# A change to a kernel

A Trainium2 kernel in raw Bass. Each change is traced through the code before it is run; then its result is given, and at the end why.

## The inputs

From the reference program:

~~~python
kernel_name = 'mk_gps_d1_gnn_r8_5b1157'
~~~

The reference program's inputs, by name, type and shape:

~~~text
x: float32 [1250, 768]
src: int32 [40000]
dst: int32 [40000]
edge_type_3: int32 [40000]
L0_gnn_W1: float32 [3, 768, 768]
L0_gnn_q1: float32 [768, 4]
L0_gnn_k1: float32 [768, 4]
L0_gnn_b1: float32 [768]
L0_gnn_W2: float32 [3, 768, 768]
L0_gnn_q2: float32 [768, 1]
L0_gnn_k2: float32 [768, 1]
L0_gnn_b2: float32 [768]
L0_mix_W_qkv: float32 [768, 2304]
L0_mix_b_qkv: float32 [2304]
L0_mix_W_out: float32 [768, 768]
L0_mix_b_out: float32 [768]
L0_ffn_weight_t: int8 [768, 768]
L0_ffn_bias: float32 [768]
~~~

## The kernel

This version passes the check below. Parts that the changes do not touch are left out, as marked.

~~~python
from contextlib import ExitStack
import concourse.bass as bass
from concourse import mybir
F32 = mybir.dt.float32
F16 = mybir.dt.float16
BF16 = mybir.dt.bfloat16
I32 = mybir.dt.int32
I8 = mybir.dt.int8
U16 = mybir.dt.uint16
ALU = mybir.AluOpType
ACT = mybir.ActivationFunctionType
AX = mybir.AxisListType
ds = bass.ds
P = 128
N = 1250
D = 768
E = 40000
R = 3
# ... lines 19 to 21 left out
NB = -(-N // P)
NPAD = NB * P
# ... lines 24 to 74 left out
def build(nc, x, src, dst, et, W1, q1, k1, b1, W2, q2, k2, b2, Wqkv, bqkv, Wo, bo, wf, bf, W1t, W2t, out):
    ctx = ExitStack()
    with ctx:
        def sem(name):
            return ctx.enter_context(nc.semaphore(name))
        base = 16512
        used = [base]
        def keep(name, shape, dt, size):
            n = size
            for s in shape[1:]:
                n *= s
            t = nc.alloc_sbuf_tensor_at(name, shape, dt, offset=used[0])
            used[0] += -(-n // 32) * 32
            return t
        def place(name, shape, dt, offset):
            return nc.alloc_sbuf_tensor_at(name, shape, dt, offset=base + KEEP + -(-offset // 32) * 32)
        ident = keep("ident", [P, P], F32, 4)
        ident16 = keep("ident16", [P, P], F16, 2)
        identb = keep("identb", [P, P], BF16, 2)
        pat = keep("pat", [P, QN], U16, 2)
        iota_l = keep("iota_l", [P, P], F16, 2)
        neg_w = keep("neg_w", [P, NWN], F32, 4)
        kcol = keep("kcol", [P, NB, 2 * R * H], F32, 4)
# ... lines 98 to 105 stand in the diff
        fmv = keep("fmv", [P, NDB, 2], F32, 4)
        frstd = keep("frstd", [P, NDB, 1], F32, 4)
        tick = keep("tick", [P, 2], F32, 4)
        ones = keep("ones", [P, P], F32, 4)
        tabrow = keep("tabrow", [1, NTAB], I32, 4)
        wqk_hi = keep("wqk_hi", [P, K6, 2 * R * H], F16, 2)
        wqk_lo = keep("wqk_lo", [P, K6, 2 * R * H], F16, 2)
        wqk2_hi = keep("wqk2_hi", [P, K6, 2 * R], F16, 2)
        wqk2_lo = keep("wqk2_lo", [P, K6, 2 * R], F16, 2)
        codeT = keep("codeT", [P, NTP], F32, 4)
        sloT = keep("sloT", [P, NTP], F32, 4)
        zrow = keep("zrow", [P, 8], F16, 2)
        bcol = keep("bcol", [P, K6], F32, 4)
        bres = keep("bres", [P, K6], F32, 4)
        bsplit = keep("bsplit", [P, 3, K6], BF16, 2)
        ocol = keep("ocol", [P, K6], F32, 4)
        o2col = keep("o2col", [P, K6], F32, 4)
        osplit = keep("osplit", [P, 3, K6], BF16, 2)
        bq1 = keep("bq1", [P, K6], F32, 4)
        nbq = keep("nbq", [P, K6], F32, 4)
        bone = keep("bone", [2 * 3, P], BF16, 2)
        assert used[0] <= base + KEEP, used
        xt_hi = place("xt_hi", [P, K6, NPAD], F16, 0)
        xt_lo = place("xt_lo", [P, K6, NPAD], F16, 15360)
        wst = [place(f"wst{j}", [P, K6, CW], F32, 30720 + 9216 * j) for j in range(2)]
        w_hi = [place(f"w_hi{j}", [P, K6, CW], F16, 49152 + 4608 * j) for j in range(2)]
        w_lo = [place(f"w_lo{j}", [P, K6, CW], F16, 58368 + 4608 * j) for j in range(2)]
        X = place("X", [P, NB, D], F32, 67584)
# ... lines 134 to 139 stand in the diff
        yt_hi = place("yt_hi", [P, K6, NPAD], F16, 159984)
        yt_lo = place("yt_lo", [P, K6, NPAD], F16, 159984 + 15360)
        q_m = [place(f"q_m{j}", [P, RG], F32, 70656 + 1280 * j) for j in range(NRG)]
        kvd = place("kvd", [P, K6, AW], F32, 134144)
# ... lines 144 to 236 left out
        ps = ctx.enter_context(nc.psum_tensor("ps", [P, 8, 512], F32))
# ... lines 238 to 255 left out
        def sub(t, i):
            v = t[:, ds(i, 1)]
# ... lines 258 to 260 left out
            return v.rearrange(f"p o {' '.join(names)} -> p (o {names[0]}) {' '.join(names[1:])}")
        consts_done = sem("consts_done")
        x_in = [sem(f"x_in{p}") for p in range(NB // 2)]
        bias_in = sem("bias_in")
        st_done = sem("st_done")
# ... lines 266 to 271 stand in the diff
        tl_done = sem("tl_done")
        w_in = [sem(f"w_in{j}") for j in range(2)]
        w_hi_done = sem("w_hi_done")
        w_lo_done = sem("w_lo_done")
        g_done = sem("g_done")
# ... lines 277 to 314 left out
        tab_io = sem("tab_io")
# ... lines 316 to 319 left out
        pat_done = sem("pat_done")
# ... lines 321 to 409 left out
        def store_window(sp, w, stage, u):
            sp.wait_ge(ct_ev, w + 2)
            sp.dma_start(ct_d[:, ds(w, 1), :].rearrange("p o n -> p (o n)"), stage[u][:, :]).then_inc(ct_out[u], 16)
# ... lines 413 to 483 left out
        def _(sp):
            for p in range(NB // 2 - 1):
                sp.dma_start(X[:, 2 * p:2 * p + 2, :], x[2 * p * P:(2 * p + 2) * P, :].rearrange("(b p) d -> p b d", p=P)).then_inc(x_in[p], 16)
            sp.dma_start(X[:, NB - 2, :], x[(NB - 2) * P:(NB - 1) * P, :]).then_inc(x_in[NB // 2 - 1], 16)
            sp.wait_ge(consts_done, 1)
            sp.dma_start(X[0:TAIL, NB - 1, :], x[(NB - 1) * P:N, :]).then_inc(x_in[NB // 2 - 1], 16)
# ... lines 490 to 504 left out
            sp.dma_start(tab_d.rearrange("o w -> w o"), tabi[:, :]).then_inc(tab_io, 16)
            sp.wait_ge(tab_io, 16)
            sp.dma_start(tabrow[:, :], tab_d[:, :]).then_inc(tab_io, 16)
# ... lines 508 to 662 left out
            def weights_piece2(m, k):
                sp.dma_start(wst[m % 2][:, ds(k, 1), :], CH2[m][:, ds(k, 1), :]).then_inc(w_in[m % 2], 16)
            for m in range(2 * R):
# ... lines 666 to 672 left out
                def block_pair(m, ii):
                    if M2_0 <= m < M2_0 + 3:
                        for jw in range(2):
                            w = 2 * (NB // 2 * (m - M2_0) + ii) + jw
                            sp.wait_ge(mk2_step, 2 * w + 1)
                            sp.dma_start(mb2[jw][0:WK, :], mb_d[ds(w, 1), :, :].rearrange("o p n -> (o p) n")).then_inc(mb_in[jw], 16)
# ... lines 679 to 683 left out
                    if m == M2_0 + 3:
                        for u in range(2):
                            b = 2 * ii + u
                            sp.dma_start(x2[0][:, ds(b, 1), 0:2 * D], x2_d[0, ds(b, 1), :, :].rearrange("b p n -> p b n")).then_inc(x2_in[0], 16)
# ... lines 688 to 729 left out
        def _(pool):
            pool.memset(X[:, NB - 1, :], 0.0).then_inc(consts_done, 1)
            pool.memset(ident[:, :], 0.0)
            pool.memset(ones[:, :], 1.0)
            pool.memset(cst[:, 0:1], 1e-5)
            pool.memset(cst[:, 1:2], -0.5)
            pool.memset(cst[:, 2:3], -MAGIC)
            pool.memset(cst[:, 4:4 + K6], 0.0)
            pool.memset(cst[:, 3:4], -BIG).then_inc(consts_done, 1)
            pool.wait_ge(consts_done, 2)
            pool.affine_select(out=ident[:, :], in_=ident[:, :], compare_op=ALU.not_equal, fill=1.0, base=0,
                               pattern=[[-1, P]], channel_multiplier=1).then_inc(consts_done, 1)
            pool.wait_ge(consts_done, 3)
            pool.tensor_copy(ident16[:, :], ident[:, :]).then_inc(consts_done, 1)
# ... lines 744 to 757 left out
            pool.affine_select(out=bone[:, :], in_=bone[:, :], compare_op=ALU.is_gt, fill=4992.0, base=-2, pattern=[[0, P]], channel_multiplier=1)
            pool.tensor_copy(identb[:, :], ident[:, :]).then_inc(consts_done, 1)
            def rstd_part(j, n, mean_var, out, rows=P):
                pool.wait_ge(mv_done, n + 1)
# ... lines 762 to 770 stand in the diff
            pool.tensor_scalar(qkn[:, :, :, :], qkn[:, :, :, :], SPLIT, None, ALU.mult).then_inc(qk_ready, 1)
            pool.tensor_scalar(qkn2[:, :, :], qkn2[:, :, :], SPLIT, None, ALU.mult).then_inc(qk_ready, 1)
            pool.wait_ge(qk_ready, 66)
            pool.tensor_copy(qk_hi[:, :, :, :], qkn[:, :, :, :]).then_inc(qk_ready, 1)
            pool.tensor_copy(qk2_hi[:, :, :], qkn2[:, :, :]).then_inc(qk_ready, 1)
            pool.wait_ge(qk_ready, 68)
            pool.tensor_tensor(qk_lo[:, :, :, :], qkn[:, :, :, :], qk_hi[:, :, :, :], ALU.subtract).then_inc(qk_ready, 1)
            pool.tensor_tensor(qk2_lo[:, :, :], qkn2[:, :, :], qk2_hi[:, :, :], ALU.subtract).then_inc(qk_ready, 1)
# ... lines 779 to 781 left out
            pool.tensor_tensor(nbq[:, :], cst[:, 4:4 + K6], bq_col[:, :], ALU.subtract).then_inc(bq_done, 1)
# ... lines 783 to 786 left out
            pool.tensor_tensor(o2col[:, :], ocol[:, :], osplit[:, 0, :], ALU.subtract).then_inc(ob_step, 1)
# ... lines 788 to 790 left out
            pool.tensor_tensor(ocol[:, :], o2col[:, :], osplit[:, 1, :], ALU.subtract).then_inc(ob_step, 1)
# ... lines 792 to 795 left out
            pool.tensor_tensor(bres[:, :], bcol[:, :], bsplit[:, 0, :], ALU.subtract).then_inc(bf_step, 1)
# ... lines 797 to 799 left out
            pool.tensor_tensor(bcol[:, :], bres[:, :], bsplit[:, 1, :], ALU.subtract).then_inc(bf_step, 1)
# ... lines 801 to 823 left out
            pool.memset(xt_hi[:, :, ND:NPAD], 0.0)
# ... lines 825 to 830 left out
            def p_low(g, r, ss):
                for j in range(2):
# ... lines 833 to 835 left out
                    pool.tensor_tensor(pl2[j][:, 0:GW], p2[j][:, :], ph2[j][:, 0:GW], ALU.subtract).then_inc(plo_done, 1)
# ... lines 837 to 840 left out
            for g in range(NG):
                for r in range(R):
                    if g < NG - 1 or r == 0:
                        with pool.Fori(1 if g == 0 and r == 0 else 0, NB // 2) as ss:
                            p_low(g, r, ss)
                    else:
                        for ss in range(NB // 2):
                            p_low(g, r, ss)
                            for b in stats_of(r, ss):
                                rstd_part(b % 2, NB + b, fmv[:, b, :], frstd[:, b, :], DB)
            for b in range(NDB - 2, NDB):
                rstd_part(b % 2, NB + b, fmv[:, b, :], frstd[:, b, :], DB)
        @block.scalar
        def _(act):
            def w_hi_part(c):
                act.wait_ge(w_in[c % 2], 16 * loads_to(c))
# ... lines 857 to 871 stand in the diff
            def window_out(w, bank, stage, u, stored):
                act.wait_ge(ct_cnt, w + 1)
                act.wait_ge(ct_out[u], 16 * stored + 16)
                act.activation(stage[u][:, :].rearrange("p (q n) -> p q n", q=2), ps[:, bank:bank + 2, 0:QH], ACT.Copy).then_inc(ct_ev, 1)
            for c in range(2):
                with act.Fori(0, NB // 2) as ii:
                    for j in range(2):
# ... lines 879 to 881 left out
                        act.activation(ev_m[j][:, :], ev_t[j][:, :], ACT.Relu, scale=-1.0).then_inc(kv_m, 1)
                        act.wait_ge(kv_m, n + 1)
                        act.activation(ev_m[j][:, :], ev_m[j][:, :], ACT.Exp, scale=-1.0).then_inc(kv_e, 1)
                        if c == 1:
                            window_out(W_K + 2 * ii + j, 2 * j, cb, j, ii)
                w_hi_part(c + 2)
            for c in range(2):
                with act.Fori(0, NB // 2) as ii:
# ... lines 890 to 892 left out
                w_hi_part(c + 4)
# ... lines 894 to 898 left out
            def wt_high(t):
# ... lines 900 to 902 left out
                act.activation(wt_hi[t % 3][:, :], wt[t % 6][:, :], ACT.Copy, scale=SPLIT).then_inc(wt_hi_done, 1)
            act.wait_ge(bq_done, 1)
            for c in range(2):
                for fb in range(3):
# ... lines 907 to 912 left out
                    for g in range(NRG):
# ... lines 914 to 917 left out
                        act.activation(q_m[g][:, :], ps[:, g, 0:RG], ACT.Relu, bias=nbq[:, q:q + 1], scale=-1.0).then_inc(q_mm, 1)
                        act.wait_ge(q_mm, n + 1)
                        act.activation(q_m[g][:, :], q_m[g][:, :], ACT.Exp, scale=-1.0).then_inc(q_ee, 1)
                    late_out(wa + QW - 1)
                w_hi_part(C_O + c)
            for i in range(NB):
                for hf in range(2):
                    act.wait_ge(y_tr, 2 * i + hf + 1)
                    act.activation(yt_hi[:, 3 * hf:3 * hf + 3, i * P:(i + 1) * P], ps[:, 2 + hf, 0:3 * P].rearrange("p (k n) -> p k n", k=3),
                                   ACT.Copy).then_inc(y_hi, 1)
                for w in block_windows(i):
                    late_out(w)
                if i == 2:
                    act.wait_ge(wt_used, WT_TILES)
                    act.activation(wqk_hi[:, :, :], ps[:, 4, 0:K6 * 2 * R * H].rearrange("p (k n) -> p k n", k=K6), ACT.Copy, scale=SPLIT ** -2).then_inc(wqk_step, 1)
                    act.activation(wqk2_hi[:, :, :], ps[:, 5, 0:K6 * 2 * R].rearrange("p (k n) -> p k n", k=K6), ACT.Copy, scale=SPLIT ** -2).then_inc(wqk_step, 1)
            for g, (b0, b1) in enumerate(ROWS):
                act.wait_ge(kr_done, g + 1)
                act.activation(kq[:, b0 * P:b1 * P], ps[0:2 * R * H, g, 0:(b1 - b0) * P], ACT.Copy).then_inc(kr_out, 1)
            act.wait_ge(kc_free, 1)
            act.activation(kcol_leak[:, :, :], kcol[:, :, R * H:2 * R * H], ACT.Copy, scale=0.2).then_inc(kl_done, 1)
            act.sem_inc(ev_out[0], 16)
            act.sem_inc(ev_out[1], 16)
            def node_values(n):
# ... lines 942 to 944 left out
                act.activation(kbc[0:WK, h, :].rearrange("p (q n) -> p q n", q=3), ps[0:WK, b:b + 3, 0:ND // 3], ACT.Copy).then_inc(kb_done, 1)
            node_values(0)
            node_values(1)
            def xr_part(n):
                if n % NB == 0 and n == 2 * NB:
                    act.wait_ge(g_free, 6 * NB + 2)
                if n >= 2 * NB:
                    act.wait_ge(ev_out[n % 2], 16 * ((n - 2 * NB) // 2) + 16)
                    act.wait_ge(g_done, 4 * NB + n + 1)
                    act.activation(ev[n % 2][:, :], ps[:, 6 + n % 2, 0:CW], ACT.Copy).then_inc(g_free, 1)
                if n % NB == NB - 1 and n // NB + 2 < 2 * R + 2:
                    w_hi_part(C_O + n // NB + 2)
            def mask(w):
# ... lines 958 to 964 left out
                act.activation(mt[w % 2][:, :, :].rearrange("p a (u k) -> p u a k", u=2),
                               CT[:, 2 * w:2 * w + 2, :, :, :].rearrange("p u a r d -> p u a (r d)"),
                               ACT.Relu, bias=cst[:, 3:4], scale=BIG).then_inc(mt_done, 1)
            def mask_out(w):
# ... lines 969 to 973 left out
                act.activation(mb[w % 2][0:WK, :], psb[0:WK, o:o + ND], ACT.Copy).then_inc(mb_done, 1)
# ... lines 975 to 986 left out
            for n in range(S1 // PM, NE):
# ... lines 988 to 992 left out
                if 0 <= j < 2:
                    act.activation(tb[j][:, :], qbc[0][:, 1, :], ACT.Exp, bias=kcol_leak[:, j, 0:1]).then_inc(y_exp, 1)
                elif 2 <= j < 4:
                    act.activation(vb_f[j - 2][:, :], qbc[0][:, 0, :], ACT.Exp, bias=kcol[:, j - 2, R * H:R * H + 1]).then_inc(x_done, 1)
            def head_tail(h, step):
                b0, b1 = PARTS[step // 3]
                if step % 3 == 0:
# ... lines 1000 to 1002 left out
                    act.activation(he_e[0:DB, b0:b1, :], he_m[0:DB, b0:b1, :], ACT.Relu, scale=-1.0).then_inc(hx_step, 1)
                elif step % 3 == 1:
                    act.wait_ge(hx_step, 6 * h + step)
                    act.activation(he_e[0:DB, b0:b1, :], he_e[0:DB, b0:b1, :], ACT.Exp, scale=-1.0).then_inc(hx_step, 1)
                else:
                    act.activation(he[0:DB, b0:b1, 0:HD], he_m[0:DB, b0:b1, :], ACT.Relu).then_inc(hx_step, 1)
            def head_sums(h):
# ... lines 1010 to 1012 left out
                for b0, b1 in PARTS:
                    bank = bank_of(h, b0)
                    act.activation(he[0:DB, b0:b1, :].rearrange("p (a b) n -> p a (b n)", b=2), ps[0:DB, bank:bank + (b1 - b0) // 2, 0:2 * (HD + 1)],
                                   ACT.Copy).then_inc(he_done, 1)
            def pair(i, ss, sums_of=None):
                a, n = i % R * H + i // R, i * NB + 2 * ss
                for j in range(2):
                    act.wait_ge(v_step, n + j + 1)
                    act.activation(tb[j][:, :], qbc[i % 2][:, 1, :], ACT.Exp, bias=sub(kcol_leak, 2 * ss + j)[:, a:a + 1]).then_inc(y_exp, 1)
                if sums_of is not None:
                    head_sums(sums_of)
                for j in range(2):
                    act.wait_ge(p_done, n + j + 1)
                    act.activation(vb[j][:, :], qbc[i % 2][:, 0, :], ACT.Exp, bias=sub(kcol, 2 * ss + j)[:, R * H + a:R * H + a + 1]).then_inc(x_done, 1)
# ... lines 1027 to 1044 left out
            def ht_hi(hf, k0, k1):
                for k in range(k0, k1):
                    b, n = BLOCKS[k], hf * NDB + k
                    act.wait_ge(tr_done, 2 * NB + n + 1)
                    act.activation(xt_hi[:, 3 * hf:3 * hf + 3, b * DB:(b + 1) * DB],
                                   ps[:, n % 4, 0:3 * DB].rearrange("p (k n) -> p k n", k=3), ACT.Copy).then_inc(th_done, 1)
# ... lines 1051 to 1056 left out
            for g, (b0, b1) in enumerate(ROWS):
                act.wait_ge(kr_done, len(ROWS) + g + 1)
                act.activation(kq2[:, b0 * P:b1 * P], ps[0:2 * R, g, 0:(b1 - b0) * P], ACT.Copy).then_inc(kr_out, 1)
            act.wait_ge(kc_free, 2)
            act.activation(kcol_leak[:, :, 0:R], kcol[:, :, R:2 * R], ACT.Copy, scale=0.2).then_inc(kl_done, 1)
            w_hi_part(C_2 + 1)
            def x2_hi(m, ii):
                for j in range(2):
# ... lines 1065 to 1067 left out
                    act.activation(ev2[j][:, 1, :], ps[:, 6 + j, 0:CW], ACT.Copy).then_inc(xr_hi, 1)
# ... lines 1069 to 1073 left out
            def p_hi(g, r, ss):
                n = U2 + (g * R + r) * NB + 2 * ss
                for j in range(2):
                    act.wait_ge(p_done, n + j + 3)
                    act.wait_ge(mm_done, n + j + 1)
                    act.activation(ph2[j][:, 0:GW], p2[j][:, :], ACT.Copy).then_inc(phi_done, 1)
            for m in range(2 * R):
                c = C_2 + m + 1
                if 1 <= m < 2 * R - 1:
                    with act.Fori(0, 3) as ii:
# ... lines 1084 to 1086 left out
                        act.activation(w_hi[c % 2][:, ds(2 * ii, 2), :], wst[c % 2][:, ds(2 * ii, 2), :], ACT.Copy).then_inc(w_hi_done, 1)
# ... lines 1088 to 1099 left out
            def transposed(b):
# ... lines 1101 to 1103 left out
                act.activation(fqt[b % 2][:, :, 0:DB], ps16[:, b % 2 if b >= 2 else 6 + b, 0:K6 * DB].rearrange("p (k n) -> p k n", k=K6), ACT.Copy).then_inc(f_cp, 1)
            def quantised(b):
                act.wait_ge(f_step, 3 * b + 3)
                act.activation(fq[b][0:DB, :], fn[b % 2][0:DB, :], ACT.Identity, bias=cst[0:DB, 2:3]).then_inc(fq_done, 1)
            for g in range(NG):
                for r in range(R):
# ... lines 1110 to 1112 left out
                    else:
                        for ss in range(NB // 2):
                            exponentials2(g, r, ss)
                            if 1 <= ss <= 3:
                                act.wait_ge(wf_in, 16)
                                k2 = slice(2 * ss - 2, 2 * ss)
                                act.activation(wf16[:, k2, :], wf8[:, k2, :].bitcast(I8), ACT.Copy).then_inc(wf_done, 1)
# ... lines 1120 to 1130 left out
        def _(dve):
            dve.sem_inc(tl_done, 4)
# ... lines 1133 to 1136 left out
            def tables(k):
                if k == 0:
# ... lines 1139 to 1143 left out
                    dve.scalar_tensor_tensor(e_key[0:rest, 2, :], e_flt[0:rest, 2, 1, :], 3.0, e_flt[0:rest, 2, 2, :], ALU.mult, ALU.add).then_inc(e_step, 1)
# ... lines 1145 to 1155 left out
                elif k == 1:
# ... lines 1157 to 1168 left out
                    for rows, c in edges:
                        dve.tensor_tensor(e_code[0:rows, c, :], e_blk[0:rows, c, :], e_key[0:rows, c, :], ALU.add)
                        last = dve.scalar_tensor_tensor(e_lo[0:rows, c, :], e_blk[0:rows, c, :], -float(P) / A_STEP, e_flt[0:rows, c, 0, :], ALU.mult, ALU.add)
                    last.then_inc(blk_done, 1)
                    dve.wait_ge(consts_done, 5)
                    dve.tensor_copy(pat[:, :], patf[:, :]).then_inc(pat_done, 1)
# ... lines 1175 to 1180 left out
                elif k == 3:
# ... lines 1182 to 1185 left out
                    dve.scalar_tensor_tensor(ovl[:, :], srow[:, 1, :], wlo[:, 0:1], wrk[:, :], ALU.is_ge, ALU.mult).then_inc(e_row, 1)
                    dve.wait_ge(e_row, 3)
                    dve.scalar_tensor_tensor(srow[:, 0, :], ovl[:, :], -1000.0, tix[:, 1, :], ALU.mult, ALU.add)
                    dve.tensor_tensor(srow[:, 1, :], ovl[:, :], tix[:, 0, :], ALU.mult).then_inc(e_row, 1)
                    dve.wait_ge(e_row, 4)
                    dve.tensor_reduce(tab[:, 3:4], srow[:, 0, :], AX.X, ALU.min)
                    dve.tensor_reduce(tab[:, 4:5], srow[:, 1, :], AX.X, ALU.max).then_inc(e_row, 1)
                elif k == 4:
# ... lines 1194 to 1196 left out
                    dve.tensor_tensor(tab[:, 5:6], tab[:, 4:5], tab[:, 0:1], ALU.subtract).then_inc(e_base, 1)
# ... lines 1198 to 1200 left out
                    dve.tensor_scalar(tab[:, 7:8], tab[:, 6:7], 1.0 / TM, MAGIC, ALU.mult, ALU.add).then_inc(e_base, 1)
                    dve.wait_ge(e_base, 4)
                    dve.tensor_scalar(tab[:, 1:2], tab[:, 7:8], MAGIC, None, ALU.subtract).then_inc(e_row, 1)
                    dve.wait_ge(e_tr, 2)
                    dve.wait_ge(e_row, 6)
                    dve.scalar_tensor_tensor(tab[:, 6:7], tab[:, 1:2], 512.0, tab[:, 0:1], ALU.mult, ALU.add)
# ... lines 1207 to 1209 left out
            def row_stats(src, j, n, mean_var, rows=P):
                for hf in range(2):
                    dve.bn_stats(stat[0:rows, j, hf, :], src[0:rows, hf * CW:(hf + 1) * CW]).then_inc(st_done, 1)
                dve.wait_ge(st_done, 2 * n + 2)
                dve.memset(tick[:, j:j + 1], 0.0)
                dve.bn_aggr(mean_var[0:rows, :], stat[0:rows, j, :, :].rearrange("p a b -> p (a b)")).then_inc(mv_done, 1)
# ... lines 1216 to 1222 stand in the diff
                    for hf in range(2):
                        lo_half(2 * p + j, j, hf)
# ... lines 1225 to 1238 stand in the diff
                dve.tensor_scalar(oh_q[0:ET, u, :], pat[0:ET, :], codes[:, k:k + 1], neg_w[0:ET, ds(w, 1)], ALU.subtract, ALU.is_equal)
                return dve.tensor_scalar(oh_p[0:ET, u, :], iota_l[0:ET, :], slots[:, k:k + 1], None, ALU.is_equal)
            def one_hots(w, tile0, count, first):
                tf = nc.s_assert_within(tile0, 0, NT - 1, skip_runtime_bounds_check_because="the table holds first tiles of 0 to NT - 1")
                codes, slots = codeT[0:ET, ds(tf, TF)], sloT[0:ET, ds(tf, TF)]
# ... lines 1244 to 1248 left out
                with dve.Fori(0, count) as jj:
                    n1 = dve.snap(first + jj + 1)
                    t0 = dve.snap(nc.s_assert_within(tf + TM * jj + TF, TF, NTP - TM, skip_runtime_bounds_check_because="tile0 + TF + TM * count <= NTP for every window of the table"))
                    more, more_slots = codeT[0:ET, ds(t0, TM)], sloT[0:ET, ds(t0, TM)]
# ... lines 1253 to 1256 left out
            def w_lo_part(c):
# ... lines 1258 to 1261 left out
                dve.tensor_tensor(w_lo[c % 2][:, :, :], wst[c % 2][:, :, :], w_hi[c % 2][:, :, :], ALU.subtract).then_inc(w_lo_done, 1)
            def count_part(w):
                one_hots(w, *window(dve, w))
            def k_sum(c, n, j):
                dve.wait_ge(g_done, n + 1)
                dve.wait_ge(kv_out, n + 1)
                dve.tensor_tensor(ev_t[j][:, :], ps[:, 6 + j, 0:CW], bk_bc[:, c * CW:(c + 1) * CW], ALU.add).then_inc(g_free, 1)
            def k_part(c, n, j, k_block):
# ... lines 1270 to 1275 stand in the diff
                for j in range(2):
                    k_sum(0, 2 * p + j, j)
                if p < 3:
                    tables(2 + p)
                for j in range(2):
# ... lines 1281 to 1289 stand in the diff
                        of_w = window(dve, W_K + 2 * ii + j + 1)
                        k_sum(1, NB + 2 * ii + j, j)
                        one_hots(W_K + 2 * ii + j + 1, *of_w)
                    for j in range(2):
                        k_part(1, NB + 2 * ii + j, j, sub(KF, 2 * ii + j))
                if i0 == 0:
                    w_lo_part(2)
            for c in range(2):
                for i0, i1 in ((0, 1), (1, NB // 2)):
                    with dve.Fori(i0, i1) as ii:
# ... lines 1300 to 1307 left out
                    if i0 == 0:
                        w_lo_part(3 + c)
            count_part(W_S + 1)
            count_part(W_S + 2)
# ... lines 1312 to 1321 left out
            def wt_low(t, k):
                dve.wait_ge(wt_hi_done, t + 1)
                dve.scalar_tensor_tensor(wt_lo[k % 3][:, :], wt[k][:, :], SPLIT, wt_hi[k % 3][:, :], ALU.mult, ALU.subtract).then_inc(wt_lo_done, 1)
            def query_block(q):
                wa = W_Q + QW * q
                for k in range(K6):
                    wt_low(6 * q + k, k)
                    if k in (1, 3, 4)[:QW - 1]:
                        count_part(wa + (1, 3, 4).index(k) + 1)
# ... lines 1331 to 1335 left out
                count_part(wa + QW)
# ... lines 1337 to 1362 left out
            for i in range(NB):
                if i + 1 < NB:
                    normalised(i + 1)
                for hf in range(2):
                    dve.wait_ge(y_hi, 2 * i + hf + 1)
                    dve.tensor_tensor(yt_lo[:, 3 * hf:3 * hf + 3, i * P:(i + 1) * P], ps[:, 2 + hf, 0:3 * P].rearrange("p (k n) -> p k n", k=3),
                                      yt_hi[:, 3 * hf:3 * hf + 3, i * P:(i + 1) * P], ALU.subtract).then_inc(y_lo, 1)
# ... lines 1370 to 1372 left out
                if i == 3:
                    dve.wait_ge(wqk_step, 2)
                    dve.scalar_tensor_tensor(wqk_lo[:, :, :], ps[:, 4, 0:K6 * 2 * R * H].rearrange("p (k n) -> p k n", k=K6), SPLIT ** -2, wqk_hi[:, :, :],
                                             ALU.mult, ALU.subtract).then_inc(wqk_step, 1)
                    dve.scalar_tensor_tensor(wqk2_lo[:, :, :], ps[:, 5, 0:K6 * 2 * R].rearrange("p (k n) -> p k n", k=K6), SPLIT ** -2, wqk2_hi[:, :, :],
                                             ALU.mult, ALU.subtract).then_inc(wqk_step, 1)
# ... lines 1379 to 1390 left out
            for w in range(NW):
# ... lines 1392 to 1394 left out
                for k, h in enumerate(range(H - 1, -1, -1)):
# ... lines 1396 to 1403 left out
                    dve.tensor_tensor_reduce(out=tt_junk[k][0:WK, :], in0=kbc[0:WK, h, :], in1=mb[w % 2][0:WK, :], scale=1.0, scalar=2 * BIG,
                                             op0=ALU.subtract, op1=ALU.max, accum_out=mkt[0:WK, h, w:w + 1]).then_inc(mk_step, 1)
                if w in LO_AT:
                    w_lo_part(C_X + LO_AT.index(w))
            def softmax_tables(t0, nh, tr_count, q_sem, q_count, mr, qr, al, al2, mx, mx2, tq):
# ... lines 1409 to 1419 left out
                dve.scalar_tensor_tensor(al2[0:NW, :, :, :].rearrange("p a b c -> p (a b c)"), flat, 0.2, flat, ALU.mult, ALU.max).then_inc(t_step, 1)
# ... lines 1421 to 1425 left out
                dve.scalar_tensor_tensor(mx[0:NW, :, :], mx2[0:NW, :, :], 1e-2 * BIG, mx2[0:NW, :, :], ALU.is_gt, ALU.mult).then_inc(t_step, 1)
                dve.wait_ge(t_step, t0 + 8)
                tv = tq[0:NW, :, :, :].rearrange("p s (r h) d -> p s r h d", r=R)
                for r in range(R):
                    dve.tensor_tensor(tv[:, 0, r, :, :], qv[:, r, :, :], mx[0:NW, :, :], ALU.subtract).then_inc(t_step, 1)
                    dve.scalar_tensor_tensor(tv[:, 1, r, :, :], qv[:, r, :, :], 0.2, mx[0:NW, :, :], ALU.mult, ALU.subtract).then_inc(t_step, 1)
# ... lines 1432 to 1470 left out
            def weights_pair(i, ss, vb=vb):
# ... lines 1472 to 1477 left out
                for j in range(2):
                    dve.wait_ge(v_step, n + j + 3)
                    dve.wait_ge(mm_done, n + j + 1)
                    dve.scalar_tensor_tensor(pf[j][:, 0:ND].rearrange("p (w d) -> p w d", d=WN), vb[j][:, :].rearrange("p (w d) -> p w d", d=WN), 2.0,
                                             CT[:, :, ds(2 * ss + j, 1), r, :].rearrange("p w o d -> p w (o d)"),
                                             ALU.min, ALU.mult).then_inc(p_done, 1)
# ... lines 1484 to 1501 left out
            def ht_lo(hf, k0, k1):
                for k in range(k0, k1):
                    b, n = BLOCKS[k], hf * NDB + k
                    dve.wait_ge(th_done, 2 * NB + n + 1)
                    dve.tensor_tensor(xt_lo[:, 3 * hf:3 * hf + 3, b * DB:(b + 1) * DB],
                                      ps[:, n % 4, 0:3 * DB].rearrange("p (k n) -> p k n", k=3),
                                      xt_hi[:, 3 * hf:3 * hf + 3, b * DB:(b + 1) * DB], ALU.subtract).then_inc(tl_done, 1)
# ... lines 1509 to 1517 left out
            def x2_lo(m, ii):
                for j in range(2):
                    dve.wait_ge(xr_hi, m * NB + 2 * ii + j + 1)
                    dve.tensor_tensor(ev2[j][:, 0, :], ps[:, 6 + j, 0:CW], ev2[j][:, 1, :], ALU.subtract).then_inc(g_free, 1)
            def maxima2(m, ii):
                for jw in range(2):
# ... lines 1524 to 1527 left out
                    dve.tensor_tensor_reduce(out=tt_junk2[jw][0:WK, :], in0=kbc2[0:WK, :], in1=mb2[jw][0:WK, :], scale=1.0, scalar=2 * BIG,
                                             op0=ALU.subtract, op1=ALU.max, accum_out=mk2[jw][0:WK, :]).then_inc(mk2_step, 1)
                    dve.wait_ge(mk2_step, 2 * w + 5)
                    dve.tensor_copy(mkt[0:WK, 0, ds(w, 1)], mk2[jw][0:WK, :]).then_inc(mk2_step, 1)
            def low_piece(c, k):
                dve.wait_ge(w_hi_done, parts_to(c - 1) + k + 1)
                weights_free(dve, c - 2)
                dve.tensor_tensor(w_lo[c % 2][:, ds(2 * k, 2), :], wst[c % 2][:, ds(2 * k, 2), :], w_hi[c % 2][:, ds(2 * k, 2), :],
                                  ALU.subtract).then_inc(w_lo_done, 1)
# ... lines 1537 to 1545 left out
            def p_count(g, r, ss):
                n = U2 + (g * R + r) * NB + 2 * ss
                for j in range(2):
                    dve.wait_ge(x_done, n + j + 1)
                    dve.wait_ge(plo_done, n - U2 + j + 1)
                    dve.scalar_tensor_tensor(p2[j][:, :].rearrange("p (w d) -> p w d", d=WN), v2[j][:, :].rearrange("p (w d) -> p w d", d=WN), 2.0,
                                             CT[:, g * GN:(g + 1) * GN, ds(2 * ss + j, 1), r, :].rearrange("p w o d -> p w (o d)"),
                                             ALU.min, ALU.mult).then_inc(p_done, 1)
# ... lines 1554 to 1572 left out
            def group_out(g):
                dve.wait_ge(mm_done, H * R * NB + (g + 1) * R * NB + 2)
                for b in range(2):
# ... lines 1576 to 1585 left out
                    for hf in range(2):
                        dve.scalar_tensor_tensor(y[0:DB, hf * CW:(hf + 1) * CW], ps[0:DB, bank + hf, 0:CW], oz[b][0:DB, 1:2],
                                                 ac[b][0:DB, hf * CW:(hf + 1) * CW], ALU.mult, ALU.add).then_inc(o_step, 1)
# ... lines 1589 to 1591 left out
            def quantise(b):
                j = b % 2
                dve.wait_ge(rstd_done, NB + b + 1)
                if b >= 2:
                    dve.wait_ge(fq_done, b - 1)
                dve.tensor_scalar(fn[j][0:DB, :], fx[0:DB, b, :], fmv[0:DB, b, 0:1], frstd[0:DB, b, :], ALU.subtract, ALU.mult).then_inc(f_step, 1)
                dve.wait_ge(f_step, 3 * b + 1)
                dve.tensor_scalar(fn[j][0:DB, :], fn[j][0:DB, :], 50.0, MAGIC, ALU.mult, ALU.add).then_inc(f_step, 1)
                dve.wait_ge(f_step, 3 * b + 2)
                dve.tensor_scalar(fn[j][0:DB, :], fn[j][0:DB, :], MAGIC + 127.0, MAGIC - 128.0, ALU.min, ALU.max).then_inc(f_step, 1)
            for g in range(NG):
                dve.wait_ge(q2b_in[g % 2], 16 * (g // 2 + 1))
                for r in range(R):
                    if g < NG - 1 or r == 0:
                        with dve.Fori(1 if g == 0 and r == 0 else 0, NB // 2) as ss:
                            weights_part(g, r, ss)
                    else:
                        for ss in range(NB // 2):
                            weights_part(g, r, ss)
                            for b in stats_of(r, ss):
                                if b % 4 == 0:
                                    dve.wait_ge(fx_in[b // 4], 16)
                                row_stats(fx[:, b, :], b % 2, NB + b, fmv[:, b, :], DB)
# ... lines 1615 to 1623 left out
            for b in range(NDB - 2, NDB):
                row_stats(fx[:, b, :], b % 2, NB + b, fmv[:, b, :], DB)
            def block_out(b):
                dve.wait_ge(f_mm, b + 1)
                for hf in range(2):
                    cols = slice(hf * CW, (hf + 1) * CW)
                    dve.scalar_tensor_tensor(fx[0:DB, b, cols], ps[0:DB, 4 + 2 * (b % 2) + hf, 0:CW], 0.02 * 0.01, fx[0:DB, b, cols],
                                             ALU.mult, ALU.add).then_inc(f_out, 1)
# ... lines 1632 to 1636 left out
        def _(pe):
            pe.wait_ge(consts_done, 4)
            def table_rows():
                pe.wait_ge(e_step, 4)
                pe.wait_ge(blk_done, 4)
                for c, rows in enumerate((P, P, NT - 2 * P)):
                    o = slice(c * P, c * P + rows)
                    pe.transpose(ps[0:ET, 0, o], e_code[0:rows, c, :], ident[0:rows, 0:rows])
                    pe.transpose(ps[0:ET, 1, o], e_lo[0:rows, c, :], ident[0:rows, 0:rows])
                    for m in range(2):
                        last = pe.transpose(ps[0:NTAB, 2 + m, o], tbc[0:rows, c, m, :], ident[0:rows, 0:rows])
                last.then_inc(e_tr, 1)
            def table_sums():
# ... lines 1650 to 1663 stand in the diff
                for k in range(K6):
                    a_hi, a_lo = t_hi[:, k, ds(i * P, P)], t_lo[:, k, ds(i * P, P)]
                    pe.matmul(ps[:, bank, 0:CW], a_hi, hi[:, k, :], start=(k == 0), stop=False)
                    pe.matmul(ps[:, bank, 0:CW], a_hi, lo[:, k, :], start=False, stop=False)
                    last = pe.matmul(ps[:, bank, 0:CW], a_lo, hi[:, k, :], start=False, stop=(k == K6 - 1))
                return last
            pe.wait_ge(tl_done, 2 * NB + 4)
            def count_window(w, bank, count, first):
# ... lines 1672 to 1682 left out
                with pe.Fori(0, count) as jj:
# ... lines 1684 to 1690 left out
            for i in range(NB):
                pe.wait_ge(g_free, i + 1)
                product(0, xt_hi, xt_lo, i, 6 + i % 2).then_inc(g_done, 1)
# ... lines 1694 to 1697 left out
            pe.wait_ge(tab_io, 32)
            for c in range(1, 4):
                pe.wait_ge(w_lo_done, c + 1)
                with pe.Fori(0, NB // 2) as ii:
                    for j in range(2):
# ... lines 1703 to 1706 left out
                        product(c, xt_hi, xt_lo, 2 * ii + j, 6 + j).then_inc(g_done, 1)
# ... lines 1708 to 1893 left out
            for hf in range(2):
                pe.wait_ge(hn_in[hf], 16)
                for i, b in enumerate(BLOCKS):
# ... lines 1897 to 1899 left out
                    pe.wait_ge(tl_done, 2 * NB + n + 1)
                    for k in range(3):
                        last = pe.transpose(ps[:, n % 4, k * DB:(k + 1) * DB], hn[hf][0:DB, b, k * P:(k + 1) * P], ident[0:DB, 0:DB])
                    last.then_inc(tr_done, 1)
            pe.wait_ge(tl_done, 4 * NB + 4)
# ... lines 1905 to 1907 left out
            for m in range(2 * R):
                cc = C_2 + m
                pe.wait_ge(w_lo_done, parts_to(cc))
                with pe.Fori(0, NB // 2) as ii:
                    for j in range(2):
                        pe.wait_ge(g_free, 12 * NB + m * NB + 2 * ii + j + 1)
                        product(cc, xt_hi, xt_lo, 2 * ii + j, 6 + j).then_inc(g_done, 1)
                if m == 2 * R - 2:
                    pe.wait_ge(mk2_step, 2 * NW + 4)
                    pe.wait_ge(kr_out, 2 * len(ROWS))
                    pe.transpose(ps[0:NW, 0, 0:WK], mkt[0:WK, 0, :], ident[0:WK, 0:WK]).then_inc(t_tr, 1)
# ... lines 1919 to 2014 left out
~~~

## The check

Each version is built for the chip and then run in the instruction-level simulator with its race detector on. The run must end, and the outputs must be finite and agree with the reference within bounds. A version can fail by a data race, a semaphore race, a deadlock, NaN or inf, wrong values, a read of memory that it has not written, or a refusal by the build. The simulator fills memory that was never written with NaN and refuses most reads of bytes that still belong to an earlier tile. The race detector takes semaphore waits and drains, with what follows from them, as order. Queue order serves between TensorE's matmuls and transposes, except in the row-tile case below; on another engine it does not order a compute instruction's write after an earlier compute instruction's read, whatever the distance. It also counts as data races, when nothing orders them, two engines on one PSUM bank and 32-partition quadrant, reads included; two matmuls from different row tiles of one tiling mode into one bank and quadrant; and two Pool instructions in which different Q7 cores both read or both write the same 16 partitions, the cores being counted from each operand's start partition. A wait on an engine's compute instruction covers its earlier compute instructions. Most reads of SBUF or PSUM bytes last written under another tensor's name are refused, padding included.

## Change 1, to the kernel above

~~~diff
--- before.py
+++ after.py
@@ -98,8 +98,8 @@
         kcol_leak = keep("kcol_leak", [P, NB, R * H], F32, 4)
         mkt = keep("mkt", [P, H, NW], F32, 4)
         stat = keep("stat", [P, 2, 2, 6], F32, 4)
-        mv = keep("mv", [P, 2, 2], F32, 4)
-        rstd = keep("rstd", [P, 2, 1], F32, 4)
+        mv = keep("mv", [P, 4, 2], F32, 4)
+        rstd = keep("rstd", [P, 4, 1], F32, 4)
         bq_col = keep("bq_col", [P, K6], F32, 4)
         cst = keep("cst", [P, 4 + K6], F32, 4)
         vare = keep("vare", [P, 2, 1], F32, 4)
@@ -134,6 +134,7 @@
         KF = place("KF", [P, NB, D], F32, 98304)
         V = place("V", [P, NB, K6, P + 1], F32, 129024)
         QF = place("QF", [P, K6, NPAD], F32, 98304)
+        nmr = place("nmr", [P, 4, 1], F32, 172800)
         xn = [place(f"xn{j}", [P, D], F32, 159984 + 3072 * j) for j in range(2)]
         ev_t = [place(f"ev_t{j}", [P, CW], F32, 166400 + 1536 * j) for j in range(2)]
         ev_m = [place(f"ev_m{j}", [P, CW], F32, 169600 + 1536 * j) for j in range(2)]
@@ -266,6 +267,7 @@
         mv_done = sem("mv_done")
         vare_done = sem("vare_done")
         rstd_done = sem("rstd_done")
+        nmr_done = sem("nmr_done")
         ln_done = sem("ln_done")
         tr_done = sem("tr_done")
         th_done = sem("th_done")
@@ -762,9 +764,16 @@
                 pool.tensor_tensor(vare[0:rows, j, :], mean_var[0:rows, 1:2], cst[0:rows, 0:1], ALU.add).then_inc(vare_done, 1)
                 pool.wait_ge(vare_done, n + 1)
                 pool.tensor_tensor(out[0:rows, :], vare[0:rows, j, :], cst[0:rows, 1:2], ALU.pow).then_inc(rstd_done, 1)
-            with pool.Fori(0, NB // 2) as ii:
-                for j in range(2):
-                    rstd_part(j, 2 * ii + j, mv[:, j, :], rstd[:, j, :])
+            for n in range(NB):
+                j = n % 4
+                pool.wait_ge(mv_done, n + 1)
+                if n >= 4:
+                    pool.wait_ge(ln_done, n - 3)
+                pool.tensor_tensor(nmr[:, j, :], cst[:, 4:5], mv[:, j, 0:1], ALU.subtract).then_inc(nmr_done, 1)
+                rstd_part(n % 2, n, mv[:, j, :], rstd[:, j, :])
+                pool.wait_ge(rstd_done, n + 1)
+                pool.wait_ge(nmr_done, 2 * n + 1)
+                pool.tensor_tensor(nmr[:, j, :], nmr[:, j, :], rstd[:, j, :], ALU.mult).then_inc(nmr_done, 1)
             pool.wait_ge(e_row, 7)
             pool.memset(V[:, :, :, P:P + 1].rearrange("p b k o -> p (b k) o"), 1.0).then_inc(consts_done, 1)
             pool.wait_ge(qk_ready, 64)
@@ -857,15 +866,19 @@
                 if c >= 2:
                     weights_free(act, c - 2)
                 act.activation(w_hi[c % 2][:, :, :], wst[c % 2][:, :, :], ACT.Copy).then_inc(w_hi_done, 1)
-            for i0, i1, c in ((0, NB // 2 - 1, 0), (NB // 2 - 1, NB // 2, 1)):
-                with act.Fori(i0, i1) as ii:
-                    for j in range(2):
-                        for hf in range(2):
-                            n = 2 * (2 * ii + j) + hf
-                            act.wait_ge(tr_done, n + 1)
-                            act.activation(xt_hi[:, 3 * hf:3 * hf + 3, ds((2 * ii + j) * P, P)],
-                                           ps[:, 2 * j + hf, 0:3 * P].rearrange("p (k n) -> p k n", k=3), ACT.Copy).then_inc(th_done, 1)
-                w_hi_part(c)
+            for p in range(NB // 2):
+                for j in range(2):
+                    n = 2 * p + j
+                    act.wait_ge(nmr_done, 2 * n + 2)
+                    act.activation(xn[j][:, :], X[:, n, :], ACT.Identity, bias=nmr[:, n % 4, :], scale=rstd[:, n % 4, :]).then_inc(ln_done, 1)
+                for j in range(2):
+                    for hf in range(2):
+                        i = 2 * p + j
+                        act.wait_ge(tr_done, 2 * i + hf + 1)
+                        act.activation(xt_hi[:, 3 * hf:3 * hf + 3, i * P:(i + 1) * P],
+                                       ps[:, 4 * (p % 2) + 2 * j + hf, 0:3 * P].rearrange("p (k n) -> p k n", k=3), ACT.Copy).then_inc(th_done, 1)
+                if p >= NB // 2 - 2:
+                    w_hi_part(p - (NB // 2 - 2))
             act.sem_inc(ct_ev, 1)
             act.sem_inc(ct_out[0], 16)
             act.sem_inc(ct_out[1], 16)
@@ -1216,7 +1229,7 @@
             def lo_half(i, j, hf):
                 dve.wait_ge(th_done, 2 * i + hf + 1)
                 dve.tensor_tensor(xt_lo[:, 3 * hf:3 * hf + 3, ds(i * P, P)],
-                                  ps[:, 2 * j + hf, 0:3 * P].rearrange("p (k n) -> p k n", k=3),
+                                  ps[:, 4 * (i // 2 % 2) + 2 * j + hf, 0:3 * P].rearrange("p (k n) -> p k n", k=3),
                                   xt_hi[:, 3 * hf:3 * hf + 3, ds(i * P, P)], ALU.subtract).then_inc(tl_done, 1)
             def pair_low(p):
                 for j in range(2):
@@ -1225,14 +1238,11 @@
             for p in range(NB // 2):
                 dve.wait_ge(x_in[p], 16 if p < NB // 2 - 1 else 32)
                 for j in range(2):
-                    row_stats(X[:, 2 * p + j, :], j, 2 * p + j, mv[:, j, :])
+                    if p >= 2:
+                        dve.wait_ge(nmr_done, 2 * (2 * p + j - 4) + 2)
+                    row_stats(X[:, 2 * p + j, :], j, 2 * p + j, mv[:, (2 * p + j) % 4, :])
                 if p >= 1:
                     pair_low(p - 1)
-                for j in range(2):
-                    dve.wait_ge(rstd_done, 2 * p + j + 1)
-                    dve.tensor_scalar(xn[j][:, :], X[:, 2 * p + j, :], mv[:, j, 0:1], rstd[:, j, :], ALU.subtract, ALU.mult).then_inc(ln_done, 1)
-            tables(0)
-            pair_low(NB // 2 - 1)
             for i in range(3):
                 dve.sem_inc(oh_free[i], 1)
             def one_hot(u, codes, slots, k, w):
@@ -1270,6 +1280,8 @@
                 dve.wait_ge(kv_e, n + 1)
                 dve.scalar_tensor_tensor(k_block[:, c * CW:(c + 1) * CW], ev_t[j][:, :], 0.0, ev_m[j][:, :], ALU.max, ALU.add).then_inc(kv_out, 1)
             w_lo_part(0)
+            pair_low(NB // 2 - 1)
+            tables(0)
             tables(1)
             dve.wait_ge(bias_in, 32)
             for p in range(NB // 2):
@@ -1281,9 +1293,10 @@
                     k_part(0, 2 * p + j, j, KF[:, 2 * p + j, :])
                 if p == 2:
                     w_lo_part(1)
-            dve.wait_ge(tab_io, 32)
-            dve.wait_ge(pat_done, 1)
-            count_part(0)
+                if p == 3:
+                    dve.wait_ge(tab_io, 32)
+                    dve.wait_ge(pat_done, 1)
+                    count_part(0)
             for i0, i1 in ((0, 1), (1, NB // 2)):
                 with dve.Fori(i0, i1) as ii:
                     for j in range(2):
@@ -1650,14 +1663,15 @@
                 pe.wait_ge(e_row, 6)
                 pe.wait_ge(e_const, 1)
                 pe.matmul(ps[0:NTAB, 0, 0:1], ltri[:, :], tab[:, 1:2], start=True, stop=True).then_inc(e_tr, 1)
-            with pe.Fori(0, NB // 2) as ii:
+            for p in range(NB // 2):
                 for j in range(2):
-                    i = 2 * ii + j
+                    i = 2 * p + j
                     pe.wait_ge(ln_done, i + 1)
                     for hf in range(2):
-                        pe.wait_ge(tl_done, 2 * i + hf + 1)
+                        if p >= 2:
+                            pe.wait_ge(tl_done, 2 * i + hf + 1 - 4)
                         for k in range(3):
-                            last = pe.transpose(ps[:, 2 * j + hf, k * P:(k + 1) * P], xn[j][:, (3 * hf + k) * P:(3 * hf + k + 1) * P], ident[:, :])
+                            last = pe.transpose(ps[:, 4 * (p % 2) + 2 * j + hf, k * P:(k + 1) * P], xn[j][:, (3 * hf + k) * P:(3 * hf + k + 1) * P], ident[:, :])
                         last.then_inc(tr_done, 1)
             def product(c, t_hi, t_lo, i, bank):
                 hi, lo = w_hi[c % 2], w_lo[c % 2]
~~~

### Trace

**Step 1. Hunks in order.**
- `mv` and `rstd` grow from 2 to 4 slots.
- New `nmr` [P,4,1] F32 at offset 172800.
- New semaphore `nmr_done`.
- Pool: the rstd loop is unrolled over n=0..9. It adds a subtract and a multiply into `nmr[n%4]`, with waits on `mv_done`, `ln_done`, `rstd_done` and `nmr_done`.
- ScalarE: the loop is unrolled. It now writes `xn[j]` (incrementing `ln_done`) and copies banks `4*(p%2)+2*j+hf` to `xt_hi`; `w_hi_part(0)` follows p=3 and `w_hi_part(1)` follows p=4.
- VectorE `lo_half`: same bank formula.
- VectorE main loop: a `nmr_done` wait is added, and the normalisation with its `rstd_done` wait is removed. `pair_low(4)` and `tables(0)` move after `w_lo_part(0)`, and `count_part(0)` moves into p==3.
- TensorE: unrolled, eight banks, waits on `tl_done` only from p=2.

**Step 2. Space.** N=1250 gives NB=10. In `keep`, `mv` goes from 16 to 32 bytes and `rstd` from 8 to 16. Both are padded to 32, so nothing shifts. `nmr` covers 172800 to 172816. `ev_m1` starts at 171136 and ends at 172672, and `xn1` ends near 166144, so neither overlaps. `yt_hi` (about 160000 to 175360) does cover it, but is written only after the later `y_tr` waits. ScalarE, the last reader of `nmr`, has by then waited for `tr_done` 20, which TensorE reached only after `ln_done` 10. Lines 144 to 236 place other buffers and are left out, so a collision there cannot be excluded or shown.

**Step 3. Is the new formula equal to the old?** Pool forms `cst[:,4:5] - mv[:,j,0:1]`. `cst[:,4:4+K6]` is memset to 0.0 before the increment that `pool.wait_ge(consts_done, 2)` covers. The result -mean is multiplied by rstd. ScalarE computes scale*x+bias = x*rstd - mean*rstd, the same value up to fp32 rounding. Scale and bias are [P,1] pointers in SBUF, which the Trainium skill's ScalarE page allows per partition. Padded rows have X=0, mean 0 and finite rstd, giving 0.

**Step 4. Pool counts.** n=0: the subtract makes `nmr_done` 1; `rstd_part(0,0)` waits `mv_done` 1, `vare_done` reaches 1 and `rstd_done` 1; the waits `rstd_done` 1 and `nmr_done` 1 pass; the multiply makes 2. n=4: `ln_done` 1 means ln(0) has read slot 0 of both `nmr` and `rstd`. n=9: `ln_done` 6 covers ln(5), the last user of slot 1; `nmr_done` goes 19, then 20. The in-place multiply sits behind `nmr_done` 2n+1, which also covers older Pool reads. `vare[n%2]` is rewritten after `rstd_done` n. All operands start at partition 0, so the Q7 mapping agrees.

**Step 5. Can VectorE overwrite `mv` early?** At n=4 it waits `nmr_done` 2, at n=9 `nmr_done` 12. Each is the final multiply of n-4, behind both Pool reads of `mv`. For n<4 slots are fresh.

**Step 6. What did the removed `rstd_done` wait protect?** `stat[:, j]` is written by `bn_stats` at n and was read by `bn_aggr` at n-2 on the same queue, where queue order is not enough. Between them, n-1 executes `dve.wait_ge(st_done, 2 * n + 2)` on its own `bn_stats`, issued after `bn_aggr(n-2)`. For n=2 this is `st_done` 4, covering `bn_aggr(0)`; for n=3 it is 6, covering `bn_aggr(1)`. That same wait orders the `tick` memsets.

**Step 7. ScalarE reading X and writing xn.** ln(n) waits `nmr_done` 2n+2, which follows `mv_done` n+1, which follows VectorE's `x_in` wait (32 for p=4, the tail included). X has therefore landed. `xn[0]` at p=1 is rewritten after ScalarE waited `tr_done` 4, all transposes of p=0. At p=4 it has waited 16. The write of `xn` is visible to TensorE through `ln_done`. The later `q_m` write over X by ScalarE is ordered too: its wait on `tr_done` follows TensorE's `ln_done` wait.

**Step 8. PSUM reuse.** `dve.sem_inc(tl_done, 4)` gives a start of 4. For half h=2i+hf, the bank was last used by h-8, whose low half raises `tl_done` to 4+h-7=h-3. The wait `2 * i + hf + 1 - 4` equals h-3. Numbers: i=4, hf=0 waits 5, exactly `lo_half(0,hf=0)`; i=9, hf=1 waits 16, half 11. Banks 0..7 are fresh for p=0,1. Each low half waits `th_done` h+1, so both readers of a bank are in sequence. Formulae agree: `i // 2 % 2` is p%2 in every `pair_low` call.

**Step 9. Do banks 6 and 7 collide with products?** Products begin behind `pe.wait_ge(tl_done, 2 * NB + 4)` = 24, every low half including p=4. `table_rows` is defined before, but its call is in left-out lines; it waits `e_step` and `blk_done` 4, which VectorE supplies only after `pair_low(4)` now. No overlap appears.

**Step 10. Cycle in the normalisation loop?** VectorE p=4 waits nmr of n=4,5; Pool there needs ln(0), ln(1). Then `pair_low(3)` needs ScalarE's p=3 copies, needing transposes of p=3, which need `tl_done` up to 12, `pair_low(1)`, done at p=2. ScalarE then performs `w_hi_part(0)` after p=3, which `w_lo_part(0)` awaits without needing `pair_low(4)`. Of the low halves, ScalarE p=4 needs only `tl_done` 16, `pair_low(2)`. No cycle is found. The weight loads' own waits on SP are unseen.

**Step 11. `count_part(0)` at p==3.** `tables(4)` ran at p=2, so `tab_io` 32 can arrive; `pat_done` came in `tables(1)`. TensorE's product i waits `g_free` i+1. Two banks imply an initial 2, so product 9 needs 10, reached by `k_sum(0,7)` at p=3 itself. TensorE can finish c=0 and reach `pe.wait_ge(tab_io, 32)`; `w_lo_done` 2 came at p==2. Could it then block before consuming window 0? Product(1,0) needs `g_free` 11, from p=4's `k_sum(0,8)`. If the count matmuls precede that wait, everything moves; if they follow it, three free one-hot slots could run out. The lines that hold that order are left out.

**Step 12. Remaining consumers.** `ln_done` still totals 10 after this stage, and `rstd_done` and `mv_done` still total 10, so the later `NB + b` waits keep their values. ScalarE's `ct_ev` and `ct_out` increments still precede its kv loops.

**Step 13. Weighing.** No printed line yields a race, wrong value or illegal operand. The riskiest new access is TensorE's bank rewrite two pairs later, closed by the `tl_done` wait equal to h-3; the `stat` reuse is closed by the `st_done` wait. Residual risks are a deadlock around the earlier `count_part(0)` and an unseen tensor at `nmr`'s bytes. The forecast is a pass.

Verdict before the run: it passes the check (chance of passing: 80 in 100).

### Result

The version passed the check. It also gave the right result on a Trainium2 chip.

## Why change 1 passed

A near version failed with a data race:

~~~text
RaceCondition: Single-core race (core 0)
WRITE(mv_59) without proper synchronization with prior op READ(mv_59) which is Pool instruction #29, but this WRITE is only synchronized with Pool instructions through #4.
Prior Instruction I-1474 :  PL TensorTensor wait:S[mv_done]>=R[Pool_tmp_1471] out=[dt.float32@vare_63_set:[[2, 128], [1, 1]]] in=[dt.float32@mv_59_set+1:[[4, 128], [1, 1]], dt.float32@cst_62_set:[[10, 128], [1, 1]]] op=AluOpType.add  update:S[vare_done]++1
Current Instruction I-4704 : DVE BNStatsAggregate out=[dt.float32@mv_59_set:[[4, 128], [1, 2]]] in=[dt.float32@stat_58_set:[[24, 128], [1, 12]]]  update:S[mv_done]++1
~~~

From that version to this one (the hunks that bear on the fault; 2 others are left out):

~~~diff
--- before.py
+++ after.py
@@ -99,6 +99,6 @@
         mkt = keep("mkt", [P, H, NW], F32, 4)
         stat = keep("stat", [P, 2, 2, 6], F32, 4)
-        mv = keep("mv", [P, 2, 2], F32, 4)
-        rstd = keep("rstd", [P, 2, 1], F32, 4)
+        mv = keep("mv", [P, 4, 2], F32, 4)
+        rstd = keep("rstd", [P, 4, 1], F32, 4)
         bq_col = keep("bq_col", [P, K6], F32, 4)
         cst = keep("cst", [P, 4 + K6], F32, 4)
@@ -765,10 +765,14 @@
                 pool.wait_ge(vare_done, n + 1)
                 pool.tensor_tensor(out[0:rows, :], vare[0:rows, j, :], cst[0:rows, 1:2], ALU.pow).then_inc(rstd_done, 1)
-            with pool.Fori(0, NB // 2) as ii:
-                for j in range(2):
-                    n = 2 * ii + j
-                    rstd_part(j, n, mv[:, j, :], rstd[:, j, :])
-                    pool.wait_ge(rstd_done, n + 1)
-                    pool.tensor_scalar(nmr[:, j, :], mv[:, j, 0:1], -1.0, rstd[:, j, :], ALU.mult, ALU.mult).then_inc(nmr_done, 1)
+            for n in range(NB):
+                j = n % 4
+                pool.wait_ge(mv_done, n + 1)
+                if n >= 4:
+                    pool.wait_ge(ln_done, n - 3)
+                pool.tensor_tensor(nmr[:, j, :], cst[:, 4:5], mv[:, j, 0:1], ALU.subtract).then_inc(nmr_done, 1)
+                rstd_part(n % 2, n, mv[:, j, :], rstd[:, j, :])
+                pool.wait_ge(rstd_done, n + 1)
+                pool.wait_ge(nmr_done, 2 * n + 1)
+                pool.tensor_tensor(nmr[:, j, :], nmr[:, j, :], rstd[:, j, :], ALU.mult).then_inc(nmr_done, 1)
             pool.wait_ge(e_row, 7)
             pool.memset(V[:, :, :, P:P + 1].rearrange("p b k o -> p (b k) o"), 1.0).then_inc(consts_done, 1)
@@ -1234,5 +1239,7 @@
                 dve.wait_ge(x_in[p], 16 if p < NB // 2 - 1 else 32)
                 for j in range(2):
-                    row_stats(X[:, 2 * p + j, :], j, 2 * p + j, mv[:, j, :])
+                    if p >= 2:
+                        dve.wait_ge(nmr_done, 2 * (2 * p + j - 4) + 2)
+                    row_stats(X[:, 2 * p + j, :], j, 2 * p + j, mv[:, (2 * p + j) % 4, :])
                 if p >= 1:
                     pair_low(p - 1)
~~~

The weak point is reuse of `mv`. The parent's VectorE loop ran `dve.wait_ge(rstd_done, 2 * p + j + 1)` before its `tensor_scalar`, so each Pool read of a slot was complete before the pair two blocks on overwrote it. Change 1 moves the normalisation to ScalarE and removes that wait.

The near version kept two slots and put nothing in its place. Its message shows this: `BNStatsAggregate` writes `mv_59_set`, whose rows hold 4 elements (two slots). The prior Pool add reads `mv_59_set+1`, the variance of slot 0, and VectorE is ordered with Pool only through #4, not #29. The checker therefore sees nothing between read and overwrite.

Here there are four slots. Before block n >= 4, VectorE runs `dve.wait_ge(nmr_done, 2 * (2 * p + j - 4) + 2)`. Block 4 needs 2 and block 9 needs 12. Each value is the final multiply of block n-4, which Pool issues after both its `mv` reads. A wait on an engine's compute instruction covers its earlier compute instructions, as the check states, so both reads are covered.

Pool reuses `nmr` and `rstd` only after `pool.wait_ge(ln_done, n - 3)`, the ScalarE read of block n-4. The deciding rule, a write after another engine's read needs a semaphore path, comes from the message. Four slots without the wait is not run.

The trace in hindsight. The forecast was right. Step 5 decided it: it matched the `nmr_done` values 2 and 12 to block n-4 and so closed the very overwrite that the near version's message reports. Step 4 closed the matching reuse of `nmr` and `rstd`. The recount agrees on the bank wait h-3 (5 for the first reuse, 16 for the last), on `nmr_done` ending at 20, and on `tl_done` 24.

Step 11 inferred the starting 2 of `g_free` and left open the order of the count matmuls, since the lines that hold them are left out. Step 2 left other placements unseen. The pass settles the simulator side of both doubts, no deadlock and no refused or racing bytes at `nmr`, and the chip run gave the right result.

To carry over. When work moves to another engine and its wait goes with it, list every buffer that wait released, and for each slot reused find a new wait on the last reader of the block that held it, recounting the semaphore if each block now increments it twice.
